# A change to a kernel

A Trainium2 kernel in Tile for eight cores. Each change is traced through the code before it is run; then its result is given, and at the end why.

## The reference

~~~python
import numpy as np
import jax
import jax.numpy as jnp
def _softmax(x, axis=-1):
    return jax.nn.softmax(x, axis=axis)
def _gelu(x):
    return jax.nn.gelu(x, approximate=True)
def _silu(x):
    return jax.nn.silu(x)
def _sigmoid(x):
    return jax.nn.sigmoid(x)
def _layernorm(x, axis=-1, eps=1e-05):
    m = jnp.mean(x, axis=axis, keepdims=True)
    v = jnp.var(x, axis=axis, keepdims=True)
    return (x - m) / jnp.sqrt(v + eps)
def _scatter_add(tgt, idx, src, axis=0):
    return tgt.at[idx].add(src)
def _segment_sum(src, seg, n):
    return jax.ops.segment_sum(src, seg, n)
kernel_name = 'mk_xattn_seq_d1_seqx_r8_24beea'
def setup_float32(seed: int=0):
    np.random.seed(seed)
    _w = jnp.asarray
    def _rec_inputs():
        import jax
        import jax.numpy as jnp
        _rk = jax.random.key(0)
        x = -0.000719 + 1.001 * jax.random.normal(jax.random.fold_in(_rk, 1), (4, 256, 160), jnp.float32)
        _lenS = 256 - jax.random.randint(jax.random.fold_in(_rk, 7), (4,), 0, max(1, 256 // 4) + 1, jnp.int32)
        _lenS2 = 1601 - jax.random.randint(jax.random.fold_in(_rk, 8), (4,), 0, max(1, 1601 // 4) + 1, jnp.int32)
        _ctx_2048P = jax.random.normal(jax.random.fold_in(_rk, 11), (4, 16, 256), jnp.float32)
        _ctx_2048c = jax.random.dirichlet(jax.random.fold_in(_rk, 511), 0.3 * jnp.ones((16,), jnp.float32), (4, 1601))
        _ctx_2048t = jnp.einsum('bsk,bkd->bsd', _ctx_2048c, _ctx_2048P)
        _ctx_2048t = _ctx_2048t * jax.lax.rsqrt(jnp.mean(jnp.square(_ctx_2048t)) + 1e-12) * 0.953939
        ctx_2048 = 0.00257118 + 0.99863 * (_ctx_2048t + 0.3 * jax.random.normal(jax.random.fold_in(_rk, 611), (4, 1601, 256), jnp.float32))
        fside_S_0 = jax.random.uniform(jax.random.fold_in(_rk, 12), (256,), jnp.float32, 0.0, 0.999706)
        return (x, ctx_2048, fside_S_0)
    x, ctx_2048, fside_S_0 = _rec_inputs()
    def _L0_xattn_setup():
        import jax, jax.numpy as jnp
        import numpy as np
        HEADS = 20
        NUM_TOKENS = 4
        IP_SCALE = 1.0
        SEM_SCALE = 0.5
        RESCALE = 1.0
        EPS = 1e-12
        def _l2norm(x, axis=-1):
            n = jnp.sqrt(jnp.sum(x * x, axis=axis, keepdims=True))
            return x / jnp.maximum(n, EPS)
        key = jax.random.key(0)
        ks = jax.random.split(key, 10)
        B, S, C = (2, 128, 160)
        T, E = (81, 256)
        inp = {'hidden_states': jax.random.normal(ks[0], (B, S, C), jnp.float32), 'encoder_hidden_states': jax.random.normal(ks[1], (B, T, E), jnp.float32), 'spatial_mask': jax.random.uniform(ks[2], (S,), jnp.float32), 'W_q': jax.random.normal(ks[3], (C, C), jnp.float32) * C ** (-0.5), 'W_k': jax.random.normal(ks[4], (E, C), jnp.float32) * E ** (-0.5), 'W_v': jax.random.normal(ks[5], (E, C), jnp.float32) * E ** (-0.5), 'W_k_ip': jax.random.normal(ks[6], (E, C), jnp.float32) * E ** (-0.5), 'W_v_ip': jax.random.normal(ks[7], (E, C), jnp.float32) * E ** (-0.5), 'W_out': jax.random.normal(ks[8], (C, C), jnp.float32) * C ** (-0.5), 'b_out': jnp.zeros((C,), jnp.float32)}
        return inp
    _L0_xattn_all = _L0_xattn_setup()
    _L0_xattn_in = {k: v for k, v in _L0_xattn_all.items() if k in ('W_q', 'W_k', 'W_v', 'W_k_ip', 'W_v_ip', 'W_out', 'b_out')}
    del _L0_xattn_all
    return {'x': x, 'ctx_2048': ctx_2048, 'fside_S_0': fside_S_0, 'L0_xattn_W_q': _L0_xattn_in['W_q'], 'L0_xattn_W_k': _L0_xattn_in['W_k'], 'L0_xattn_W_v': _L0_xattn_in['W_v'], 'L0_xattn_W_k_ip': _L0_xattn_in['W_k_ip'], 'L0_xattn_W_v_ip': _L0_xattn_in['W_v_ip'], 'L0_xattn_W_out': _L0_xattn_in['W_out'], 'L0_xattn_b_out': _L0_xattn_in['b_out']}
def reference_float32(x, ctx_2048, fside_S_0, L0_xattn_W_q, L0_xattn_W_k, L0_xattn_W_v, L0_xattn_W_k_ip, L0_xattn_W_v_ip, L0_xattn_W_out, L0_xattn_b_out):
    import jax
    import jax.numpy as jnp
    def _L0_xattn_ref(hidden_states, encoder_hidden_states, spatial_mask, W_q, W_k, W_v, W_k_ip, W_v_ip, W_out, b_out):
        import jax, jax.numpy as jnp
        import numpy as np
        HEADS = 20
        NUM_TOKENS = 4
        IP_SCALE = 1.0
        SEM_SCALE = 0.5
        RESCALE = 1.0
        EPS = 1e-12
        def _l2norm(x, axis=-1):
            n = jnp.sqrt(jnp.sum(x * x, axis=axis, keepdims=True))
            return x / jnp.maximum(n, EPS)
        B, S, C = hidden_states.shape
        H = HEADS
        Dh = C // H
        attn_scale = Dh ** (-0.5)
        residual = hidden_states
        text_ehs = encoder_hidden_states[:, :-NUM_TOKENS]
        ip_ehs = encoder_hidden_states[:, -NUM_TOKENS:]
        def heads(x):
            return x.reshape(B, -1, H, Dh).transpose(0, 2, 1, 3)
        q = heads(hidden_states @ W_q)
        k_t = heads(text_ehs @ W_k)
        v_t = heads(text_ehs @ W_v)
        scores_t = jnp.einsum('bhsd,bhtd->bhst', q, k_t) * attn_scale
        probs_t = jax.nn.softmax(scores_t, axis=-1)
        text_out = jnp.einsum('bhst,bhtd->bhsd', probs_t, v_t)
        text_out = text_out.transpose(0, 2, 1, 3).reshape(B, S, C)
        k_ip = heads(ip_ehs @ W_k_ip)
        v_ip = heads(ip_ehs @ W_v_ip)
        attn_scores = jnp.einsum('bhsd,bhnd->bhsn', q, k_ip) * attn_scale
        qsem = jnp.einsum('bhst,bte->bhse', probs_t, text_ehs)
        qsem = _l2norm(qsem)
        ip_n = _l2norm(ip_ehs)
        sem = jnp.einsum('bhse,bne->bhsn', qsem, ip_n)
        sem = jax.lax.stop_gradient(sem)
        fused = attn_scores + SEM_SCALE * sem
        probs_ip = jax.nn.softmax(fused, axis=-1)
        probs_ip = probs_ip * spatial_mask[None, None, :, None]
        ip_out = jnp.einsum('bhsn,bhnd->bhsd', probs_ip, v_ip)
        ip_out = ip_out.transpose(0, 2, 1, 3).reshape(B, S, C)
        out = text_out + IP_SCALE * ip_out
        out = out @ W_out + b_out
        out = out + residual
        return out / RESCALE
    x = _L0_xattn_ref(x, ctx_2048, fside_S_0, L0_xattn_W_q, L0_xattn_W_k, L0_xattn_W_v, L0_xattn_W_k_ip, L0_xattn_W_v_ip, L0_xattn_W_out, L0_xattn_b_out)
    return x
_drawn_inputs = setup_float32
def setup_float32(seed=0):
    import zlib
    import numpy as np
    out = dict(_drawn_inputs(seed))
    spreads = {'L0_xattn_b_out': (0.0, 0.1)}
    factors = {}
    for name, (base, spread) in spreads.items():
        noise = np.random.default_rng([zlib.crc32(name.encode()), seed]).standard_normal(out[name].shape)
        drawn = base * np.exp(spread * noise) if base else spread * noise
        out[name] = jnp.asarray(drawn.astype(out[name].dtype))
    for name, factor in factors.items():
        out[name] = (out[name] * factor).astype(out[name].dtype)
    return out
def setup_inputs():
    return {k: jnp.asarray(v).astype(jnp.bfloat16) for k, v in setup_float32(0).items()}
def reference(**inputs):
    out = reference_float32(**{k: v.astype(jnp.float32) for k, v in inputs.items()})
    return jax.tree.map(lambda v: v.astype(jnp.bfloat16), out)
~~~

## The kernel

This version passes the check below. Parts that the changes do not touch are left out, as marked.

~~~python
import numpy as np
import concourse.bass as bass
import concourse.tile as tile
from concourse import mybir
from concourse.libnrt import PhysicalAddress, get_dma_mask_from_physical, logical_to_physical_core_id
BF = mybir.dt.bfloat16
F32 = mybir.dt.float32
AF = mybir.ActivationFunctionType
OP = mybir.AluOpType
AX = mybir.AxisListType
NG, NJ = 5, 3
NQ = 3
W = 280
UW = 269
SCALE = 8.0 ** -0.5
LN_SCALE = float(2.0 ** 20)
PRE = "fffff a f a a f a f a f a 2 aaa 2 a 2 a 2 3 a 2 aaa 3 3"
POST = ("2 3 3", "3 2", "2 3 3")
LIMIT = 60.0
def input_shard_spec():
    b = ("core_a", "core_b")
    return {"x": (b, None, None), "ctx_2048": (b, None, None),
            "L0_xattn_W_q": (None, "hbm"), "L0_xattn_W_k": (None, "hbm"), "L0_xattn_W_v": (None, "hbm"),
            "L0_xattn_W_k_ip": (None, "hbm"), "L0_xattn_W_v_ip": (None, "hbm"), "L0_xattn_W_out": ("hbm", None)}
def kernel(tc, ins, outs):
    nc = tc.nc
    out = outs[0]
    x, ctx, fs = ins["x"], ins["ctx_2048"], ins["fside_S_0"]
    wq, wk, wv = ins["L0_xattn_W_q"], ins["L0_xattn_W_k"], ins["L0_xattn_W_v"]
    wki, wvi = ins["L0_xattn_W_k_ip"], ins["L0_xattn_W_v_ip"]
    wo, bo = ins["L0_xattn_W_out"], ins["L0_xattn_b_out"]
    from contextlib import ExitStack
    with ExitStack() as es:
        sb = es.enter_context(tc.tile_pool(name="sb", bufs=1))
        wk_pool = es.enter_context(tc.tile_pool(name="wkp", bufs=2))
        ps = es.enter_context(tc.tile_pool(name="ps", bufs=1, space=bass.MemoryType.PSUM))
        vcopy, acopy, pcopy = nc.vector.tensor_copy, nc.scalar.copy, nc.gpsimd.tensor_copy
        def bank(shape, dt=F32, name="bk", tag="ub"):
            return ps.tile(shape, dt, name=name, tag=tag, bufs=2)
        EC = [sb.tile([128, 12, W], BF, name=f"EC{c}") for c in range(2)]
        main = ctx[0, 0:1536, :].rearrange("(p c) e -> p c e", c=12)
        eye = sb.tile([128, 128], BF, name="eye")
        m16 = sb.tile([128, 4, 4], F32, name="m16")
        maskt = sb.tile([128, 4], F32, name="maskt")
        MK = sb.tile([128, 4, 128], BF, name="MK")
        xt = sb.tile([128, 2, 160], BF, name="xt")
        WQ = sb.tile([80, 176], BF, name="WQ")
        WK = sb.tile([128, 176], BF, name="WK")
        WVI = sb.tile([128, 2, 84], BF, name="WVI")
        WKI = sb.tile([128, 176], BF, name="WKI")
        WVP = sb.tile([128, 2, 80], BF, name="WVP")
        WOT = sb.tile([80, 160], BF, name="WOT")
        WW = sb.tile([121, 160], BF, name="WW")
        m80 = sb.tile([80, 10], F32, name="m80")
        eyeh = sb.tile([128, 128], BF, name="eyeh")
        fsb = sb.tile([128, 2], BF, name="fsb")
        tl = sb.tile([65, 256], BF, name="tl")
        ET5 = sb.tile([128, 5, W], BF, name="ET5")
        warm = sb.tile([128, 512], BF, name="warm")
        ones = sb.tile([128, 128], BF, name="ones")
        ET_ = mybir.EngineType
# ... lines 62 to 64 left out
        nc.vector.memset(warm[:], 0.0)
        nc.vector.memset(eye[:], 1.0)
        nc.vector.memset(m16[:], 1.0)
        nc.gpsimd.affine_select(eye[:], eye[:], [[-1, 128]], OP.is_equal, 0.0, base=0, channel_multiplier=1)
        nc.gpsimd.affine_select(m16[:], m16[:], [[-8, 4], [-32, 4]], OP.is_ge, 0.0, base=0, channel_multiplier=1)
        nc.gpsimd.affine_select(m16[:], m16[:], [[8, 4], [32, 4]], OP.is_ge, 0.0, base=7, channel_multiplier=-1)
        nc.vector.tensor_reduce(maskt[:], m16[:], AX.X, OP.add)
        vcopy(MK[:], maskt[:].unsqueeze(2).to_broadcast([128, 4, 128]))
        nc.sync.dma_start(out=xt[:], in_=x[0, :, :].rearrange("(i b k) c -> k i b c", b=2, k=2))
        nc.scalar.dma_start(out=EC[0][:, 0:4, 8:264], in_=main[:, 0:4, :])
        nc.gpsimd.dma_start(out=tl[:], in_=ctx[0, 1536:1601, :])
# ... lines 76 to 80 left out
        for j in range(2):
            nc.sync.dma_start(out=ET5[64 * j:64 * j + 64, :, 8:264],
                              in_=ctx[0, 1536:1600, :].unsqueeze(1).to_broadcast([64, 5, 256]))
        nc.sync.dma_start(out=EC[1][:, :, 8:264], in_=main[:, :, :])
        for k in range(2):
            nc.sync.dma_start(out=fsb[64 * k:64 * k + 64], in_=fs[:].rearrange("(i b k) -> k i b", b=2, k=2)[k])
        nc.sync.dma_start(out=WW[120:121, :], in_=bo[:].rearrange("(a c) -> a c", a=1))
        nc.sync.dma_start(out=WKI[:, 0:160], in_=wki[:, :].rearrange("(p a) c -> p (a c)", a=2))
        nc.sync.dma_start(out=WVP[:], in_=wvi[:, :].rearrange("(p a) c -> p a c", a=2))
        nc.sync.dma_start(out=WOT[:], in_=wo[:, :])
        nc.sync.dma_start(out=WW[40:120, :], in_=wo[:, :])
        nc.vector.memset(WQ[:, 160:176], 0.0)
        nc.vector.memset(WK[:, 160:176], 0.0)
# ... lines 94 to 98 left out
        nc.gpsimd.memset(m80[:], 1.0)
        nc.gpsimd.affine_select(m80[:], m80[:], [[-8, 10]], OP.is_ge, 0.0, base=0, channel_multiplier=1)
        nc.gpsimd.affine_select(m80[:], m80[:], [[8, 10]], OP.is_ge, 0.0, base=7, channel_multiplier=-1)
        nc.gpsimd.tensor_scalar(eyeh[:], eye[:], 0.5, None, OP.mult)
        lnb = sb.tile([128, 2], F32, name="lnb")
        nc.gpsimd.memset(lnb[:, 0:1], 1e-30)
        nc.gpsimd.memset(lnb[:, 1:2], float(0.5 * np.log(LN_SCALE)))
        def rsqrt(ap):
            nc.scalar.activation(ap, ap, AF.Ln, scale=LN_SCALE, bias=lnb[:, 0:1])
            nc.scalar.activation(ap, ap, AF.Exp, scale=-0.5, bias=lnb[:, 1:2])
        wps = bank([128, 512], F32, "wps", "ua")
        def warmup(k, n):
            for _ in range(k):
                nc.tensor.matmul(wps[:, 0:n], warm[:, 0:128], warm[:, 0:n], start=True, stop=True)
        xT = sb.tile([80, 2, 256], BF, name="xT")
        QR = sb.tile([128, NQ, 256], BF, name="QR")
        QB = [sb.tile([128, 4, 128], BF, name=f"QB_{g}") for g in range(NG)]
        ETs = [sb.tile([128, 2, 4, 128], BF, name=f"ET_{s}") for s in range(NJ)]
        KG = sb.tile([128, NQ, NJ, 128], BF, name="KG")
        VT = sb.tile([128, 12, 84], BF, name="VT")
        def qquads(lo, hi, q_ps, copy=vcopy):
            for q in range(lo, hi):
                for a in range(2):
                    for r in range(4):
                        nc.tensor.matmul(q_ps[32 * r:32 * r + 32, q - lo, :], WQ[:, 80 * a + 32 * q:80 * a + 32 * q + 32],
                                         xT[:, a, :], start=(a == 0), stop=(a == 1), tile_position=(0, 32 * r),
                                         skip_group_check=True)
            return lambda: copy(QR[:, lo:hi, :], q_ps)
        def qmask(g):
            q, m = g // 2, 2 * (g % 2)
            for j in range(2):
                nc.vector.tensor_scalar(QB[g][:].rearrange("p (b j) s -> p b j s", b=2)[:, :, j],
                                        QR[:, q, :].rearrange("p (b s) -> p b s", b=2), maskt[:, m + j:m + j + 1], None, OP.mult)
        def transposes(s, tps, engs, halves=(0, 1)):
            for eh in halves:
                for c in range(4):
                    nc.tensor.transpose(tps[eh][:, c, :], EC[0][:, 4 * s + c, 8:264].rearrange("p (e a) -> p a e", a=2)[:, eh, :], eye[:])
            for eh in halves:
                if engs[eh]:
                    engs[eh](ETs[s][:, eh], tps[eh])
        def kproj(s, q0, q1, copy, tag):
            kp = bank([128, q1 - q0, 128], F32, "kp", tag)
            for q in range(q0, q1):
                for eh in range(2):
                    for r in range(4):
                        nc.tensor.matmul(kp[32 * r:32 * r + 32, q - q0, :], WK[:, 80 * eh + 32 * q:80 * eh + 32 * q + 32],
                                         ETs[s][:, eh, r, :], start=(eh == 0), stop=(eh == 1),
                                         tile_position=(0, 32 * r), skip_group_check=True)
            return lambda: copy(KG[:, q0:q1, s, :], kp[:])
        def slots(e, c0, c1):
            ap = EC[e][:, c0:c1, :]
            return bass.AP(tensor=ap.tensor, offset=ap.offset, ap=[ap.ap[0], [W, c1 - c0], [UW, 2], [1, 8]])
        def vproj(c0, tag):
            vp = bank([128, 2, 84], F32, "vp", tag)
            for i in range(2):
                c = c0 + i
                for eh in range(2):
                    nc.tensor.matmul(vp[:, i, :], ETs[c // 4][:, eh, c % 4, :], WVI[:, eh, :],
                                     start=(eh == 0), stop=(eh == 1))
            def evac():
                vcopy(VT[:, c0:c0 + 2, :], vp[:])
                fill_v(0, c0, c0 + 2)
                fill_ip(0, c0, c0 + 2)
            return evac
        def fill_v(g, c0=0, c1=12):
            pcopy(slots(g % 2, c0, c1), VT[:, c0:c1, 16 * g:16 * g + 16].rearrange("p c (k d) -> p c k d", k=2))
        def fill_ip(c, c0=0, c1=12):
            pcopy(EC[c][:, c0:c1, 265:269], VT[:, c0:c1, 80:84])
        PT, PTT, UB = {}, {}, {}
        def scores(g, s):
            sc = ps.tile([128, 4, 512], F32, name="sc", tag="sc", bufs=1)
            for r in range(4):
                nc.tensor.matmul(sc[:, r, :], KG[32 * r:32 * r + 32, g // 2, s, :],
                                 QB[g][32 * r:32 * r + 32].rearrange("p h s -> p (h s)"),
                                 start=True, stop=True, tile_position=(32 * r, 0))
            pt = wk_pool.tile([128, 4, 4, 128], BF, name="pt", tag="pt", bufs=7)
            nc.scalar.activation(pt[:].rearrange("p r h s -> p r (h s)"), sc[:], AF.Exp, scale=SCALE)
            PT[g, s] = pt
        def ubank(g, j):
            if (g, j) in UB:
                return UB[g, j], False
            UB[g, j] = bank([128, 512], F32, f"ub{j}", "ua" if j < 2 else "ub")
            return UB[g, j], True
        def umain(g, s, heads, stop=False):
            for j in heads:
                ub, first = ubank(g, j)
                e = EC[g % 2]
                o = 0 if j % 2 == 0 else 8
                for c in range(4):
                    nc.tensor.matmul(ub[:, 0:UW], PT[g, s][:, c, j, :], e[:, 4 * s + c, o:o + UW],
                                     start=(first and c == 0), stop=(stop and c == 3))
        def utail(g, heads, stops=()):
            first = {u: ubank(g, u)[1] for u in heads}
            for u in heads:
                j, bk = u % 2, u // 2
                nc.tensor.matmul(UB[g, u][:, 0:UW], PTT["t"][64 * j:64 * j + 61, g, 128 * bk:128 * bk + 128],
                                 ET5[64 * j:64 * j + 61, g, 8 * j:8 * j + UW],
                                 start=first[u], stop=u in stops, tile_position=(64 * j, 0))
# ... lines 197 to 210 left out
        ETT = sb.tile([128, 2, 65], BF, name="ETT")
# ... lines 212 to 231 left out
        def tails():
            sc = ps.tile([128, 4, 512], F32, name="sc", tag="sc", bufs=1)
            for g in range(NG):
                r, m = g % 4, 2 * (g % 2)
                nc.tensor.matmul(sc[:, r, 256 * (g // 4):256 * (g // 4) + 256],
                                 KTB[32 * r:32 * r + 32, g // 2, m:m + 2].rearrange("p j t -> p (j t)"),
                                 QR[32 * r:32 * r + 32, g // 2, :],
                                 start=True, stop=True, tile_position=(32 * r, 0))
            ptt = sb.tile([128, NG, 256], BF, name="ptt")
            nc.scalar.activation(ptt[:, 0:4], sc[:, :, 0:256], AF.Exp, scale=SCALE)
            nc.scalar.activation(ptt[:, 4], sc[:, 0, 256:512], AF.Exp, scale=SCALE)
            PTT["t"] = ptt
        KTS = sb.tile([128, NQ, 64], BF, name="KTS")
        KTB = sb.tile([128, NQ, 4, 64], BF, name="KTB")
        VTT = sb.tile([128, 80], BF, name="VTT")
# ... lines 247 to 275 left out
        KB = sb.tile([32, NQ, 4, 4], BF, name="KB")
        VB = sb.tile([80, 10, 4], BF, name="VB")
        SIP = sb.tile([128, 2, 12, 4], F32, name="SIP")
        Y = sb.tile([128, 2, 121], BF, name="Y")
        ipn = sb.tile([128, 4], F32, name="ipn")
        ipm = sb.tile([128, 4], F32, name="ipm")
        SIN = sb.tile([128, 2, 2, 4], F32, name="SIN")
        sq = sb.tile([128, 2, 4], BF, name="sq")
        nc.gpsimd.memset(Y[:, :, 120:121], 0.5)
        nc.gpsimd.tensor_tensor(sq[:], ETT[:, :, 61:65], ETT[:, :, 61:65], OP.mult)
        fsf = sb.tile([128, 2], F32, name="fsf")
# ... lines 287 to 307 left out
        def ip_setup2():
            (b,) = ipb
            sip = b[:, 64:160]
            for bk in range(2):
                for q in range(NQ):
                    nc.tensor.matmul(sip[:, 48 * bk + 16 * q:48 * bk + 16 * q + 16], QR[0:32, q, 128 * bk:128 * bk + 128],
                                     KB[:, q].rearrange("p j n -> p (j n)"), start=True, stop=True, skip_group_check=True)
            nc.vector.tensor_scalar(SIP[:].rearrange("p b h n -> p (b h n)"), sip, SCALE, None, OP.mult)
        def vo_setup():
            b = bank([128, 512], F32, "vo")
            nc.tensor.matmul(b[0:40, 0:160], VB[:].rearrange("p h n -> p (h n)"), WOT[:], start=True, stop=True)
            vcopy(WW[0:40, :], b[0:40, 0:160])
        kmx = sb.tile([128, NQ], F32, name="kmx")
        ktm = sb.tile([128, NQ], F32, name="ktm")
        qmx = sb.tile([128, NQ], F32, name="qmx")
        zz = sb.tile([128, NQ, 16], BF, name="zz")
        flag = sb.tile([1, 1], mybir.dt.int32, name="flag")
        def kbound(q):
            nc.vector.tensor_reduce(kmx[:, q:q + 1], KG[:, q].rearrange("p s t -> p (s t)"), AX.X, OP.max,
                                    apply_absolute_value=True)
        def qbound():
            nc.vector.tensor_reduce(ktm[:], KTS[:], AX.X, OP.max, apply_absolute_value=True)
            nc.vector.tensor_reduce(qmx[:], QR[:], AX.X, OP.max, apply_absolute_value=True)
        def bound():
            nc.vector.tensor_tensor(kmx[:], kmx[:], ktm[:], OP.max)
            nc.vector.tensor_tensor(kmx[:], kmx[:], qmx[:], OP.mult)
            nc.vector.tensor_tensor(zz[:], kmx[:].unsqueeze(2).to_broadcast([128, NQ, 16]),
                                    m16[:].rearrange("p j r -> p (j r)").unsqueeze(1).to_broadcast([128, NQ, 16]), OP.mult)
        def bound2():
            bd = bank([1, 40], F32, "bd", "ub")
            nc.tensor.matmul(bd[:], ones[:, 0:1], zz[:].rearrange("p q n -> p (q n)")[:, 0:40], start=True, stop=True)
            bm = sb.tile([1, 1], F32, name="bm")
            nc.vector.tensor_reduce(bm[:], bd[:], AX.X, OP.max)
            nc.vector.tensor_scalar(flag[:], bm[:], 4.0 * LIMIT / SCALE, None, OP.is_gt)
        US = {}
        def ucopy(g, pr):
            if pr == 0:
                US[g] = wk_pool.tile([128, 2, 1064], F32, name="us", tag="us", bufs=2)
            for j in (2 * pr, 2 * pr + 1):
                b = (j % 2) * UW
                vcopy(US[g][:, pr, b:b + UW], UB[g, j][:, 0:UW])
        def phase(*gens):
            gens = list(gens)
            while gens:
                for z in list(gens):
                    if next(z, 1):
                        gens.remove(z)
        def finalize(g, split=False):
# ... lines 356 to 360 left out
            rz = wk_pool.tile([128, 2, 2], F32, name="rz", tag="rz")
            nsq = wk_pool.tile([128, 2, 2], F32, name="nsq", tag="nsq")
            f = wk_pool.tile([128, 2, 2], F32, name="f", tag="f")
            fu = wk_pool.tile([128, 4, 4], F32, name="fu", tag="fu")
            mx = wk_pool.tile([128, 4], F32, name="mx", tag="mx")
            zi = wk_pool.tile([128, 4], F32, name="zi", tag="zi")
            f4 = fu[:].rearrange("p (a b) n -> p a b n", a=2)
            z4 = zi[:].rearrange("p (a b) -> p a b", a=2)
            if not split:
                nc.vector.reciprocal(rz[:], zv)
                yield 0
            for u in range(4):
                a, b = u // 2, u % 2
                if split and b == 0:
                    nc.vector.reciprocal(rz[:, a], zv[:, a])
                    yield 0
                junk = wk_pool.tile([128, 256], BF, name="junk", tag="junk", bufs=4)
                e0 = 8 if b == 0 else UW
                ev = us[:, a, e0:e0 + 256]
                if split and u == 2:
                    nc.scalar.activation(junk[:], ev, AF.Square, scale=rz[:, a, b:b + 1], accum_out=f[:, a, b:b + 1])
                else:
                    nc.vector.scalar_tensor_tensor(junk[:], ev, rz[:, a, b:b + 1], ev, OP.mult, OP.mult,
                                                   accum_out=nsq[:, a, b:b + 1])
                    yield int(split and u == 1)
            for lo, hi in ((0, 2), (3, 4)) if split else ((0, 4),):
                fl, nl, rl = (t[:].rearrange("p a b -> p (a b)")[:, lo:hi] for t in (f, nsq, rz))
                nc.vector.tensor_tensor(fl, nl, rl, OP.mult)
                yield 0
            nc.vector.tensor_tensor(Y[:, :, 40 + 16 * g:56 + 16 * g].rearrange("p a (b d) -> p a b d", b=2), vv,
                                    rz[:].unsqueeze(3).to_broadcast([128, 2, 2, 8]), OP.mult)
            yield 0
            nc.vector.tensor_tensor(f4, ipv, ipn[:].unsqueeze(1).unsqueeze(1).to_broadcast([128, 2, 2, 4]), OP.mult)
            yield 1
            rsqrt(f[:])
            nc.vector.scalar_tensor_tensor(f[:], f[:], 1e12, rz[:], OP.min, OP.mult)
            yield 0
            nc.vector.tensor_tensor(f4, f4, f[:].unsqueeze(3).to_broadcast([128, 2, 2, 4]), OP.mult)
            yield 0
            nc.vector.tensor_tensor(f4, f4, SIP[:, :, 2 * g:2 * g + 2], OP.add)
            yield 0
            nc.vector.tensor_reduce(mx[:], fu[:], AX.X, OP.max)
            yield 0
            nc.vector.tensor_tensor(fu[:], fu[:], mx[:].unsqueeze(2).to_broadcast([128, 4, 4]), OP.subtract)
            if split:
                nc.scalar.activation(fu[:], fu[:], AF.Exp)
            yield 1
            if not split:
                nc.scalar.activation(fu[:], fu[:], AF.Exp)
            nc.vector.tensor_reduce(zi[:], fu[:], AX.X, OP.add)
            yield 0
            nc.vector.reciprocal(zi[:], zi[:])
            yield 0
            nc.vector.tensor_tensor(z4, z4, fsf[:].unsqueeze(2).to_broadcast([128, 2, 2]), OP.mult)
            yield 0
            nc.vector.tensor_tensor(Y[:, :, 8 * g:8 * g + 8].rearrange("p a (b n) -> p a b n", b=2), f4,
                                    z4.unsqueeze(3).to_broadcast([128, 2, 2, 4]), OP.mult)
            yield 1
        def small():
            return [wk_pool.tile([128, n], F32, name=nm, tag=nm, bufs=5) for nm, n in (("st", 8), ("wl", 4), ("ful", 4))]
        def finalize_last(g, u, tiles):
            st, w, fu = tiles
            bk, h = u // 2, 2 * g + u % 2
            nsq, rz, nm, zi = (st[:, i:i + 1] for i in range(4))
            ub = UB[g, u]
            e0, zc, vc = (8, 264, 0) if u % 2 == 0 else (0, 256, 261)
            vs = ub[:, vc:vc + 8]
            junk = wk_pool.tile([128, 256], BF, name="junkl", tag="junkl", bufs=2)
            nc.vector.reciprocal(rz, ub[:, zc:zc + 1])
            nc.scalar.activation(junk[:], ub[:, e0:e0 + 256], AF.Square, scale=rz, accum_out=nsq)
            rsqrt(nsq)
            yield 0
            nc.vector.scalar_tensor_tensor(w[:], ub[:, zc + 1:zc + 5], rz, ipm[:], OP.mult, OP.mult)
            yield 0
            nc.vector.tensor_scalar(Y[:, bk, 40 + 8 * h:48 + 8 * h], vs, rz, None, OP.mult)
            yield 1
            nc.vector.scalar_tensor_tensor(w[:], nsq.to_broadcast([128, 4]), 1e12, w[:], OP.min, OP.mult)
            yield 0
            yield 0
            nc.vector.tensor_tensor_reduce(fu[:], w[:], SIN[:, bk, u % 2, :], 1.0, 3e38, OP.add, OP.min, nm)
            nc.scalar.activation(fu[:], fu[:], AF.Exp, scale=-1.0, bias=nm, accum_out=zi)
            yield 1
            nc.vector.reciprocal(zi, zi)
            yield 0
            nc.vector.tensor_scalar(Y[:, bk, 4 * h:4 * h + 4], fu[:], zi, fsf[:, bk:bk + 1], OP.mult, OP.mult)
            yield 1
        def finalize_pair(g):
            rz, nsq, f, mx = (wk_pool.tile([128, 2], F32, name=nm, tag=nm) for nm in ("prz", "pnq", "pf", "pmx"))
            fu = wk_pool.tile([128, 2, 4], F32, name="pfu", tag="pfu")
            for u, (e0, zc) in enumerate(((8, 264), (0, 256))):
                junk = wk_pool.tile([128, 256], BF, name="junkl", tag="junkl", bufs=2)
                nc.vector.reciprocal(rz[:, u:u + 1], UB[g, u][:, zc:zc + 1])
                nc.scalar.activation(junk[:], UB[g, u][:, e0:e0 + 256], AF.Square, scale=rz[:, u:u + 1],
                                     accum_out=nsq[:, u:u + 1])
                if u:
                    rsqrt(nsq[:])
                yield 0
            for u, zc in enumerate((264, 256)):
                nc.vector.scalar_tensor_tensor(fu[:, u], UB[g, u][:, zc + 1:zc + 5], rz[:, u:u + 1], ipn[:], OP.mult, OP.mult)
                yield 0
            for u, vc in enumerate((0, 261)):
                h = 2 * g + u
                nc.vector.tensor_scalar(Y[:, 0, 40 + 8 * h:48 + 8 * h], UB[g, u][:, vc:vc + 8], rz[:, u:u + 1], None, OP.mult)
                yield 0
            b24 = [128, 2, 4]
            nc.vector.tensor_scalar(f[:], nsq[:], 1e12, None, OP.min)
            yield 0
            nc.vector.tensor_tensor(fu[:], fu[:], f[:].unsqueeze(2).to_broadcast(b24), OP.mult)
            yield 0
            nc.vector.tensor_tensor(fu[:], fu[:], SIP[:, 0, 2 * g:2 * g + 2], OP.add)
            yield 0
            nc.vector.tensor_reduce(mx[:], fu[:], AX.X, OP.max)
            yield 0
            nc.vector.tensor_tensor(fu[:], fu[:], mx[:].unsqueeze(2).to_broadcast(b24), OP.subtract)
            nc.scalar.activation(fu[:], fu[:], AF.Exp)
            yield 0
            nc.vector.tensor_reduce(mx[:], fu[:], AX.X, OP.add)
            yield 0
            nc.vector.reciprocal(mx[:], mx[:])
            yield 0
            nc.vector.tensor_scalar(mx[:], mx[:], fsf[:, 0:1], None, OP.mult)
            yield 0
            nc.vector.tensor_tensor(Y[:, 0, 8 * g:8 * g + 8].rearrange("p (b n) -> p b n", b=2), fu[:],
                                    mx[:].unsqueeze(2).to_broadcast(b24), OP.mult)
            yield 1
        A, B = (0, 1), (2, 3)
        every = [sb.tile([128, 2, 2, 320], BF, name=f"every{b}") for b in range(2)]
        total = [sb.tile([128, 2, 320], BF, name=f"total{b}") for b in range(2)]
        mine = [sb.tile([64, 2, 160], BF, name=f"mine{b}") for b in range(2)]
        umain(0, 0, B)
        scores(1, 0)
        utail(0, A, A)
        ucopy(0, 0)
        kbound(0)
        kbound(1)
        umain(0, 1, B)
        umain(0, 2, (2,))
# ... lines 498 to 503 left out
        place = {1: {"0A1": (1, 2), "0B1": (2, 0), "2A0": (2, 1)},
                 2: {"0A0": (2, 2), "0B0": (3, 0), "1B1": (3, 1), "2B1": (3, 2)},
                 3: {"1A1": (4, 0), "1B0": (4, 1), "2B0": (4, 2)}}
        fz = None
        for g in range(1, NG - 1):
            def block(j, units, stop=False):
                for u in units:
                    umain(g, j, (u,), stop)
                    at = place[g].get(f"{j}{'AABB'[u]}{u % 2}")
                    if at:
                        scores(*at)
# ... lines 515 to 520 left out
            if g == 1:
                rsqrt(ipn[:])
            if g > 1:
                phase(fz)
# ... lines 525 to 535 left out
            if g == 2:
                nc.gpsimd.tensor_scalar(ipm[:], ipn[:], -1.0, None, OP.mult)
                nc.gpsimd.tensor_scalar(SIN[:], SIP[:, :, 8:10], -1.0, None, OP.mult)
                for e in every:
                    nc.gpsimd.memset(e[:], 0.0)
# ... lines 541 to 544 left out
            block(1, B)
            block(2, A, True)
            ucopy(g, 0)
            if g == NG - 2:
                new = finalize(g, True)
                phase(fz, new)
            block(2, B, True)
            ucopy(g, 1)
            if g + 2 < NG:
# ... lines 554 to 559 left out
        umain(g, 1, A)
        utail(g, A + B)
        umain(g, 2, A, True)
        for s in range(NJ):
            umain(g, s, (2,), s == 2)
        for s in range(NJ):
            umain(g, s, (3,), s == 2)
        gens = dict(f=fz, a=finalize_pair(g), **{str(u): finalize_last(g, u, tiles[u]) for u in (2, 3)})
        def steps(seq):
            for ch in seq.replace(" ", ""):
                next(gens[ch])
        phase(fz, old)
        steps(PRE)
        big = nc.values_load(flag[0:1, 0:1], min_val=0, max_val=1)
        with tc.If(big > 0, preferred_fallthrough_block=True):
            KGF = sb.tile([128, 20, 448], BF, name="KGF")
            QBF = sb.tile([128, 20, 128], BF, name="QBF")
            VTF = sb.tile([128, 13, 2, 80], BF, name="VTF")
            qi = sb.tile([128, 128], BF, name="qi")
            ki = sb.tile([128, 448], BF, name="ki")
            P = sb.tile([128, 4, 384], BF, name="P")
            Pt = sb.tile([128, 64], BF, name="Pt")
            PF = sb.tile([128, 13, 128], BF, name="PF")
            rzf = sb.tile([128, 20], F32, name="rzf")
            nf = sb.tile([128, 20], F32, name="nf")
            mf = sb.tile([128, 20], F32, name="mf")
            wf = sb.tile([128, 20, 4], F32, name="wf")
            vf = sb.tile([128, 20, 8], F32, name="vf")
            kf = KGF[:].rearrange("p (b h) t -> p b h t", b=2)
            for q in range(NQ):
                n = min(4, 10 - 4 * q)
                for out_, in_ in ((kf[:, :, 4 * q:4 * q + n, 0:384], KG[:, q].rearrange("p s t -> p (s t)")),
                                  (kf[:, :, 4 * q:4 * q + n, 384:448], KTS[:, q, :])):
                    vcopy(out_, in_.unsqueeze(1).unsqueeze(1).to_broadcast([128, 2, n, in_.shape[-1]]))
            for g in range(NG):
                vcopy(QBF[:].rearrange("p (b h) t -> p b h t", b=2)[:, :, 2 * g:2 * g + 2],
                      QB[g][:].rearrange("p (b j) t -> p b j t", b=2))
            vcopy(VTF[:, 0:12], VT[:, :, 0:80].unsqueeze(2).to_broadcast([128, 12, 2, 80]))
            vcopy(VTF[:, 12], VTT[:].unsqueeze(1).to_broadcast([128, 2, 80]))
            nc.vector.memset(Pt[:], 0.0)
            with tc.For_i(0, 20, 1) as i:
# ... lines 601 to 604 left out
                sc = ps.tile([128, 4, 512], F32, name="scf", tag="sc", bufs=1)
                for r in range(4):
                    nc.tensor.matmul(sc[:, r, 0:445], qi[32 * r:32 * r + 32], ki[32 * r:32 * r + 32, 0:445],
                                     start=True, stop=True, tile_position=(32 * r, 0))
                nm = wk_pool.tile([128, 1], F32, name="nmf", tag="nmf")
                nc.vector.tensor_reduce(nm[:], sc[:, :, 0:445], AX.XY, OP.max, negate=True)
                nc.vector.tensor_scalar(nm[:], nm[:], SCALE, None, OP.mult)
                nc.scalar.activation(P[:], sc[:, :, 0:384], AF.Exp, scale=SCALE, bias=nm[:])
                nc.scalar.activation(Pt[:, 0:61], sc[:, 0, 384:445], AF.Exp, scale=SCALE, bias=nm[:])
                pp = ps.tile([128, 4, 1024], BF, name="pp", tag="sc", bufs=1)
                for c in range(12):
                    nc.tensor.transpose(pp[:, c // 4, 128 * (c % 4):128 * (c % 4) + 128],
                                        P[:, c % 4, 128 * (c // 4):128 * (c // 4) + 128], eye[:])
                nc.tensor.transpose(pp[0:64, 3, 0:128], Pt[:], eye[:])
                acopy(PF[:, 0:12, :].rearrange("p (b c) s -> p b (c s)", b=3), pp[:, 0:3, 0:512])
                acopy(PF[0:64, 12, :], pp[0:64, 3, 0:128])
                ue = bank([128, 512], F32, "ue", "ua")
                for c in range(13):
                    n = 128 if c < 12 else 61
                    nc.tensor.matmul(ue[:, 0:UW], PF[0:n, c, :], EC[0][:, c, 0:UW] if c < 12 else ET5[0:n, 0, 0:UW],
                                     start=(c == 0), stop=(c == 12))
                rz = wk_pool.tile([128, 1], F32, name="rzi", tag="rzi")
                nq = wk_pool.tile([128, 1], F32, name="nqi", tag="nqi")
                junk = wk_pool.tile([128, 256], BF, name="junkl", tag="junkl", bufs=2)
                nc.vector.reciprocal(rz[:], ue[:, 264:265])
                nc.scalar.activation(junk[:], ue[:, 8:264], AF.Square, scale=rz[:], accum_out=nq[:])
                vcopy(rzf[:, bass.ds(i, 1)], rz[:])
                vcopy(nf[:, bass.ds(i, 1)], nq[:])
                nc.vector.scalar_tensor_tensor(wf[:].rearrange("p i n -> p (i n)")[:, bass.ds(i * 4, 4)], ue[:, 265:269],
                                               rz[:], ipn[:], OP.mult, OP.mult)
                nc.vector.tensor_scalar(vf[:].rearrange("p i d -> p (i d)")[:, bass.ds(i * 8, 8)], ue[:, 0:8],
                                        rz[:], None, OP.mult)
            rsqrt(nf[:])
            nc.vector.tensor_scalar(nf[:], nf[:], 1e12, None, OP.min)
            vcopy(tiles[3][0][:, 0:1], nf[:, 19:20])
            nc.vector.tensor_scalar(tiles[3][1][:], wf[:, 19], -1.0, None, OP.mult)
            b20 = [128, 20, 4]
            nc.vector.tensor_tensor(wf[:], wf[:], nf[:].unsqueeze(2).to_broadcast(b20), OP.mult)
            nc.vector.tensor_scalar(tiles[2][1][:], wf[:, 18], -1.0, None, OP.mult)
            nc.vector.tensor_tensor(wf[:].rearrange("p (b h) n -> p b h n", b=2), wf[:].rearrange("p (b h) n -> p b h n", b=2),
                                    SIP[:, :, 0:10], OP.add)
            nc.vector.tensor_reduce(mf[:], wf[:], AX.X, OP.max)
            nc.vector.tensor_tensor(wf[:], wf[:], mf[:].unsqueeze(2).to_broadcast(b20), OP.subtract)
            nc.scalar.activation(wf[:], wf[:], AF.Exp)
            nc.vector.tensor_reduce(mf[:], wf[:], AX.X, OP.add)
            nc.vector.reciprocal(mf[:], mf[:])
            for bk in range(2):
                h = slice(10 * bk, 10 * bk + 10)
                nc.vector.tensor_scalar(mf[:, h], mf[:, h], fsf[:, bk:bk + 1], None, OP.mult)
                nc.vector.tensor_tensor(Y[:, bk, 0:40].rearrange("p (h n) -> p h n", n=4), wf[:, h],
                                        mf[:, h].unsqueeze(2).to_broadcast([128, 10, 4]), OP.mult)
                vcopy(Y[:, bk, 40:120].rearrange("p (h d) -> p h d", d=8), vf[:, h])
        yT = sb.tile([121, 2, 128], BF, name="yT")
        fin = ps.tile([128, 4, 512], F32, name="fin", tag="sc", bufs=1)
        yT_ps = [fin[0:121, 3, 0:64].bitcast(BF), bank([121, 128], BF, "yt", "ua")[:]]
        o_ps = [[fin[0:64, 1 + k, 0:160] for k in range(2)], [bank([64, 160], F32, "o10", "ua")[:], fin[0:64, 0, 0:160]]]
        def base(bk):
            for k in range(2):
                nc.tensor.matmul(o_ps[bk][k], eyeh[:, 64 * k:64 * k + 64], xt[:, bk, :], start=True, stop=False)
        def project(bk):
            for k in range(2):
                nc.tensor.matmul(o_ps[bk][k], yT[:, bk, 64 * k:64 * k + 64], WW[:], start=False, stop=True)
        base(0)
        base(1)
        steps(POST[0])
        nc.tensor.transpose(yT_ps[0], Y[:, 0, :], eye[:])
        steps(POST[1])
        vcopy(yT[:, 0, :], yT_ps[0])
        project(0)
        steps(POST[2])
        nc.tensor.transpose(yT_ps[1], Y[:, 1, :], eye[:])
        vcopy(yT[:, 1, :], yT_ps[1])
        for k in range(2):
            acopy(mine[0][:, k, :], o_ps[0][k])
        project(1)
        for k in range(2):
            (vcopy, acopy)[k](mine[1][:, k, :], o_ps[1][k])
        with tc.collective(replica_groups=[list(range(8))], shared_outs=[e[:] for e in every], sems=2) as cc:
            for bk in range(2):
                for arm in tc.SwitchCoreId([ET_.Pool]):
                    def core(r):
                        return logical_to_physical_core_id(arm.logical - arm.logical % 8 + r, arm.node_id_4, trn_type="TRN2")
                    rank, root = arm.logical % 8, core(0)
                    pa = PhysicalAddress.from_phys(root, node_id=arm.node_id_4)
                    p0 = 64 * (rank // 2 % 2)
                    cc.remote_dma(every[bk][p0:p0 + 64, rank // 4, rank % 2, :], mine[bk][:].rearrange("p k o -> p (k o)"),
                                  remote_sem=cc.sems[bk], pid=pa.pnc, routing_id=pa.rid,
                                  dma_engine_mask=get_dma_mask_from_physical(arm.pa.phys, root))
                    if rank == 0:
                        cc.wait_inc(cc.sems[bk], sum(bin(get_dma_mask_from_physical(core(r), root)).count("1")
                                                     for r in range(8)), acquire=[every[bk][:]])
        for bk in range(2):
            for hb in range(2):
                nc.vector.tensor_tensor(total[bk][:, hb, :], every[bk][:, hb, 0, :], every[bk][:, hb, 1, :], OP.add)
                (nc.sync, nc.scalar)[hb].dma_start(
                    out=out[2 * hb:2 * hb + 2, :, :].rearrange("b (i t k) o -> t (b i) (k o)", t=2, k=2)[bk],
                    in_=total[bk][:, hb, :])
        order.close()
~~~

## The check

Each version is built for the chip and then run in the instruction-level simulator with its race detector on. The run must end, and the outputs must be finite and agree with the reference within bounds. A version can fail by a data race, a semaphore race, a deadlock, NaN or inf, wrong values, a read of memory that it has not written, or a refusal by the build. The simulator fills memory that was never written with NaN and refuses most reads of bytes that still belong to an earlier tile. Tile gives a tile its slot at its first write; tiles of one tag take their slots in the order in which the code first writes them, while other ready work may be reordered; a deadlock over slots is found when the kernel is built.

## Change 1, to the kernel above

~~~diff
--- before.py
+++ after.py
@@ -14,8 +14,8 @@
 UW = 269
 SCALE = 8.0 ** -0.5
 LN_SCALE = float(2.0 ** 20)
-PRE = "fffff a f a a f a f a f a 2 aaa 2 a 2 a 2 3 a 2 aaa 3 3"
-POST = ("2 3 3", "3 2", "2 3 3")
+PRE = ("fffff a f aa f a f a f a 2 aaaa 2 2 3 aaa 2", "2 33")
+POST = ("2 3 3 3", "2 2 3 3")
 LIMIT = 60.0
 def input_shard_spec():
     b = ("core_a", "core_b")
@@ -445,7 +445,8 @@
             nc.vector.tensor_scalar(Y[:, bk, 4 * h:4 * h + 4], fu[:], zi, fsf[:, bk:bk + 1], OP.mult, OP.mult)
             yield 1
         def finalize_pair(g):
-            rz, nsq, f, mx = (wk_pool.tile([128, 2], F32, name=nm, tag=nm) for nm in ("prz", "pnq", "pf", "pmx"))
+            rz, nsq, nm, zi = (wk_pool.tile([128, 2], F32, name=nm, tag=nm) for nm in ("prz", "pnq", "pnm", "pzi"))
+            w = wk_pool.tile([128, 2, 4], F32, name="pw", tag="pw")
             fu = wk_pool.tile([128, 2, 4], F32, name="pfu", tag="pfu")
             for u, (e0, zc) in enumerate(((8, 264), (0, 256))):
                 junk = wk_pool.tile([128, 256], BF, name="junkl", tag="junkl", bufs=2)
@@ -456,33 +457,25 @@
                     rsqrt(nsq[:])
                 yield 0
             for u, zc in enumerate((264, 256)):
-                nc.vector.scalar_tensor_tensor(fu[:, u], UB[g, u][:, zc + 1:zc + 5], rz[:, u:u + 1], ipn[:], OP.mult, OP.mult)
+                nc.vector.scalar_tensor_tensor(w[:, u], UB[g, u][:, zc + 1:zc + 5], rz[:, u:u + 1], ipm[:], OP.mult, OP.mult)
                 yield 0
             for u, vc in enumerate((0, 261)):
                 h = 2 * g + u
                 nc.vector.tensor_scalar(Y[:, 0, 40 + 8 * h:48 + 8 * h], UB[g, u][:, vc:vc + 8], rz[:, u:u + 1], None, OP.mult)
                 yield 0
-            b24 = [128, 2, 4]
-            nc.vector.tensor_scalar(f[:], nsq[:], 1e12, None, OP.min)
-            yield 0
-            nc.vector.tensor_tensor(fu[:], fu[:], f[:].unsqueeze(2).to_broadcast(b24), OP.mult)
-            yield 0
-            nc.vector.tensor_tensor(fu[:], fu[:], SIP[:, 0, 2 * g:2 * g + 2], OP.add)
-            yield 0
-            nc.vector.tensor_reduce(mx[:], fu[:], AX.X, OP.max)
-            yield 0
-            nc.vector.tensor_tensor(fu[:], fu[:], mx[:].unsqueeze(2).to_broadcast(b24), OP.subtract)
-            nc.scalar.activation(fu[:], fu[:], AF.Exp)
-            yield 0
-            nc.vector.tensor_reduce(mx[:], fu[:], AX.X, OP.add)
-            yield 0
-            nc.vector.reciprocal(mx[:], mx[:])
-            yield 0
-            nc.vector.tensor_scalar(mx[:], mx[:], fsf[:, 0:1], None, OP.mult)
-            yield 0
-            nc.vector.tensor_tensor(Y[:, 0, 8 * g:8 * g + 8].rearrange("p (b n) -> p b n", b=2), fu[:],
-                                    mx[:].unsqueeze(2).to_broadcast(b24), OP.mult)
-            yield 1
+            for u in range(2):
+                nc.vector.scalar_tensor_tensor(w[:, u], nsq[:, u:u + 1].to_broadcast([128, 4]), 1e12, w[:, u], OP.min, OP.mult)
+                yield 0
+            for u in range(2):
+                nc.vector.tensor_tensor_reduce(fu[:, u], w[:, u], SIN[:, 0, u, :], 1.0, 3e38, OP.add, OP.min, nm[:, u:u + 1])
+                nc.scalar.activation(fu[:, u], fu[:, u], AF.Exp, scale=-1.0, bias=nm[:, u:u + 1], accum_out=zi[:, u:u + 1])
+                yield 0
+            nc.vector.reciprocal(zi[:], zi[:])
+            yield 0
+            for u in range(2):
+                h = 2 * g + u
+                nc.vector.tensor_scalar(Y[:, 0, 4 * h:4 * h + 4], fu[:, u], zi[:, u:u + 1], fsf[:, 0:1], OP.mult, OP.mult)
+                yield 0
         A, B = (0, 1), (2, 3)
         every = [sb.tile([128, 2, 2, 320], BF, name=f"every{b}") for b in range(2)]
         total = [sb.tile([128, 2, 320], BF, name=f"total{b}") for b in range(2)]
@@ -569,7 +562,21 @@
             for ch in seq.replace(" ", ""):
                 next(gens[ch])
         phase(fz, old)
-        steps(PRE)
+        steps(PRE[0])
+        yT = sb.tile([121, 2, 128], BF, name="yT")
+        yT0 = bank([121, 128], BF, "yt0", "ua")
+        o0 = bank([64, 2, 160], F32, "o0", "ua")
+        def block0():
+            nc.tensor.transpose(yT0[:], Y[:, 0, :], eye[:])
+            for k in range(2):
+                nc.tensor.matmul(o0[:, k, :], eyeh[:, 64 * k:64 * k + 64], xt[:, 0, :], start=True, stop=False,
+                                 skip_group_check=True)
+            acopy(yT[:, 0, :], yT0[:])
+            for k in range(2):
+                nc.tensor.matmul(o0[:, k, :], yT[:, 0, 64 * k:64 * k + 64], WW[:], start=False, stop=True,
+                                 skip_group_check=True)
+        steps(PRE[1])
+        block0()
         big = nc.values_load(flag[0:1, 0:1], min_val=0, max_val=1)
         with tc.If(big > 0, preferred_fallthrough_block=True):
             KGF = sb.tile([128, 20, 448], BF, name="KGF")
@@ -618,7 +625,7 @@
                 nc.tensor.transpose(pp[0:64, 3, 0:128], Pt[:], eye[:])
                 acopy(PF[:, 0:12, :].rearrange("p (b c) s -> p b (c s)", b=3), pp[:, 0:3, 0:512])
                 acopy(PF[0:64, 12, :], pp[0:64, 3, 0:128])
-                ue = bank([128, 512], F32, "ue", "ua")
+                ue = bank([128, 512], F32, "ue", "ub")
                 for c in range(13):
                     n = 128 if c < 12 else 61
                     nc.tensor.matmul(ue[:, 0:UW], PF[0:n, c, :], EC[0][:, c, 0:UW] if c < 12 else ET5[0:n, 0, 0:UW],
@@ -654,31 +661,21 @@
                 nc.vector.tensor_tensor(Y[:, bk, 0:40].rearrange("p (h n) -> p h n", n=4), wf[:, h],
                                         mf[:, h].unsqueeze(2).to_broadcast([128, 10, 4]), OP.mult)
                 vcopy(Y[:, bk, 40:120].rearrange("p (h d) -> p h d", d=8), vf[:, h])
-        yT = sb.tile([121, 2, 128], BF, name="yT")
+            block0()
         fin = ps.tile([128, 4, 512], F32, name="fin", tag="sc", bufs=1)
-        yT_ps = [fin[0:121, 3, 0:64].bitcast(BF), bank([121, 128], BF, "yt", "ua")[:]]
-        o_ps = [[fin[0:64, 1 + k, 0:160] for k in range(2)], [bank([64, 160], F32, "o10", "ua")[:], fin[0:64, 0, 0:160]]]
-        def base(bk):
-            for k in range(2):
-                nc.tensor.matmul(o_ps[bk][k], eyeh[:, 64 * k:64 * k + 64], xt[:, bk, :], start=True, stop=False)
-        def project(bk):
-            for k in range(2):
-                nc.tensor.matmul(o_ps[bk][k], yT[:, bk, 64 * k:64 * k + 64], WW[:], start=False, stop=True)
-        base(0)
-        base(1)
+        yT1 = bank([121, 128], BF, "yt1", "ub")
+        o1 = [fin[0:64, k, 0:160] for k in range(2)]
+        for k in range(2):
+            nc.tensor.matmul(o1[k], eyeh[:, 64 * k:64 * k + 64], xt[:, 1, :], start=True, stop=False)
         steps(POST[0])
-        nc.tensor.transpose(yT_ps[0], Y[:, 0, :], eye[:])
+        acopy(mine[0][:], o0[:])
         steps(POST[1])
-        vcopy(yT[:, 0, :], yT_ps[0])
-        project(0)
-        steps(POST[2])
-        nc.tensor.transpose(yT_ps[1], Y[:, 1, :], eye[:])
-        vcopy(yT[:, 1, :], yT_ps[1])
+        nc.tensor.transpose(yT1[:], Y[:, 1, :], eye[:])
+        vcopy(yT[:, 1, :], yT1[:])
         for k in range(2):
-            acopy(mine[0][:, k, :], o_ps[0][k])
-        project(1)
+            nc.tensor.matmul(o1[k], yT[:, 1, 64 * k:64 * k + 64], WW[:], start=False, stop=True)
         for k in range(2):
-            (vcopy, acopy)[k](mine[1][:, k, :], o_ps[1][k])
+            (vcopy, acopy)[k](mine[1][:, k, :], o1[k])
         with tc.collective(replica_groups=[list(range(8))], shared_outs=[e[:] for e in every], sems=2) as cc:
             for bk in range(2):
                 for arm in tc.SwitchCoreId([ET_.Pool]):
~~~

### Trace

**Step 1. The hunks.**
- `PRE`/`POST`: `PRE` becomes a pair of strings and `POST` has two strings. They order the generators `f`, `a`, `2`, `3`.
- `finalize_pair`: new tiles `pnm`, `pzi`, `pw`; reads `ipm` and `SIN`, not `ipn` and `SIP`; writes `Y[:, 0]`.
- After `phase(fz, old)`: `yT` moves up, `yT0` and `o0` are new banks of tag `ua`, and `block0` transposes, projects and sums block 0 before the `If`.
- `ue` moves from tag `ua` to `ub`.
- `block0()` is repeated inside the `If`.
- Tail: `fin` holds only `o1` in its banks 0 and 1, `yT1` uses tag `ub`, `mine[0]` is copied from `o0`.

**Step 2. Do the generators still reach their ends in time?**
The new `finalize_pair` yields 2 + 2 + 2 + 2 + 2 + 1 + 2 = 13 times. `PRE[0]` has `a` 1 + 2 + 1 + 1 + 1 + 4 + 3 = 13 times, so the last `Y` write is emitted and no `next` runs past the end. `f` is called 5 + 4 = 9 times, as before.
`finalize_last` yields 8 times. `2` is called 4 + 1 before the `If`, then 1 + 2, making 8. `3` is called 1 + 2 before, then 3 + 2, making 8. The counts fit.

**Step 3. Does the fallback find the generators where it expects them?**
It stores an unmultiplied `w` in `tiles[3][1]` and a multiplied one in `tiles[2][1]`. At the `If`, `3` has made 3 steps, so its min-multiply is still to come. `2` has made 5, and its multiply was step 4. Both agree.

**Step 4. The algebra of `finalize_pair`.**
`ipm` is `ipn` times -1.0, and `SIN` is `SIP[:, :, 8:10]` times -1.0. Both are written in the `g == 2` trip. The pair is used with g = 4, so heads 8 and 9 match `SIN[:, 0, u, :]`.
The reduce gives `fu` = -fused and `nm` = min(-fused) = -max. Then `Exp` with `scale=-1.0, bias=nm` gives exp(fused - max), with its sum in `zi`. `zi` columns 0 and 1 are both written before `reciprocal(zi[:], zi[:])`. The final `tensor_scalar` multiplies by 1/sum and by `fsf[:, 0:1]`. The values are right, and the operands have the forms `finalize_last` uses, here in SBUF.

**Step 5. Could tag `ua` deadlock?**
`ua` has two slots, last held by `UB[4,0]` and `UB[4,1]`. `finalize_pair` reads them only in its first six steps (square, `w`, V columns), all inside `PRE[0]`. `yT0` and `o0` are first written after that, in `block0()`, so both slots can be released.
`o0` is held until `acopy(mine[0][:], o0[:])`, past the `If`. Would `ue` in the loop block on it? `ue` now takes tag `ub`. `UB[4,2]` and `UB[4,3]` are last read in the third steps of `2` and `3`, before the `If`. `yT1` takes `ub` afterwards. No printed line makes a cycle.

**Step 6. Is `Y[:, 0, :]` complete at the transpose?**
Columns for heads 8 and 9 come from `a`, which is finished. Heads 6 and 7 come from `f`, whose last two stages are 5 + 4 = 9 yields, all called. Column 120 was set by the memset. `2` and `3` write only `Y[:, 1]`. The fallback rewrites `Y` and calls `block0` again, and its transpose and `start=True` matmuls begin afresh. `yT0` has 128 two-byte elements per partition, an even unit-step run, so the packed transpose write lands in place.

**Step 7. The accumulation in `o0`.**
`o0 = bank([64, 2, 160], F32, "o0", "ua")` takes 2 × 160 × 4 = 1280 bytes per partition, so both halves lie in one 2 KiB bank. Before the change, block 0 used `fin[0:64, 1 + k, 0:160]`, one bank for each k.
The TensorE sequence on that bank is:
- base k = 0, `start=True, stop=False`: columns 0–159 receive 0.5·x, and their bits are set.
- base k = 1, `start=True, stop=False`: columns 160–319 receive 0.5·x.
- project k = 0, `start=False`.
- project k = 1, `start=False`.

Does the second `start=True` touch the first half? Both outputs start at partition 0 and cover 64 partitions, quadrants 0 and 1. "PSUM — Partial Sum Buffer" in the Trainium skill states that a first matmul clears the written bits of the whole bank in every quadrant it writes, leaving the data alone. Thus base k = 1 clears the bits of columns 0–159 and sets only 160–319.
Project k = 0 then meets clear bits and overwrites: columns 0–159 hold the projection alone, and 0.5·x is gone. Project k = 1 meets set bits and adds correctly. TensorE matmuls complete in program order, and both start matmuls are emitted before either projection. Waiting on `yT` delays the projections only.

**Step 8. Does anything save or stop it?**
`skip_group_check=True` is on all four matmuls, so the group check is not what stops this. The `If` copy of `block0` repeats the same four matmuls. `qquads`, `kproj` and `vproj` close each group before opening the next in the same bank and quadrant, while `sip` uses single matmuls, so none of them has two groups open at once.
`acopy(mine[0][:], o0[:])` carries the loss onward. `mine[0][:, 0, :]` goes to `every[0]`, and `total[0]` adds two cores' parts. Each part lacks its half of the residual, so the k = 0 rows of block 0 lose x whole. With x of spread about 1, a quarter of the output rows are off by about 1. The overwritten values are finite.

**Step 9. The remaining tail.**
`o1` has k = 0 in `fin` bank 0 and k = 1 in bank 1, so its two groups do not clear each other. `yT1` lies in another tile. `mine[0]` and `o0` both have shape [64, 2, 160]. Both `mine` tiles are filled before `tc.collective`. The extra SBUF is a few small tiles. `finalize` and the sections around the last trip are partly left out, and the fault of step 7 does not rest on them.

**Step 10. Weighing.**
Generator counts, slots and the rewritten softmax hold. One fault remains: two open groups with `start=True` in the single bank of `o0`. It is certain on every schedule, since TensorE order is fixed, and it raises no error by itself. The forecast is a build and run that finish, with finite outputs missing the residual on the k = 0 rows of block 0.

Verdict before the run: it gives wrong values (chance of passing: 4 in 100).

### Result

The version gave wrong values.

~~~text
AssertionError: relative error 3.966262e-01 > 2e-2
assert 0.39662622385032076 < 0.02
~~~

## Trying a fix

Step 7 found this fault: the relative error 3.966262e-01 against 2e-2 fits the residual lost from `o0[:, 0, :]`. This repair lets only the k = 0 base matmul clear the shared bank, so that k = 1 overwrites its clear columns and both projections add.

~~~diff
--- before.py
+++ after.py
@@ -570,5 +570,5 @@
             nc.tensor.transpose(yT0[:], Y[:, 0, :], eye[:])
             for k in range(2):
-                nc.tensor.matmul(o0[:, k, :], eyeh[:, 64 * k:64 * k + 64], xt[:, 0, :], start=True, stop=False,
+                nc.tensor.matmul(o0[:, k, :], eyeh[:, 64 * k:64 * k + 64], xt[:, 0, :], start=(k == 0), stop=False,
                                  skip_group_check=True)
             acopy(yT[:, 0, :], yT0[:])
~~~

The k = 0 base matmul clears the bank in quadrants 0 and 1. The k = 1 base finds clear bits in columns 160 to 319, overwrites and sets them, leaving the first half's bits set. Both projections then add, in the `If` copy too. The patch now relies on k = 0 running before k = 1; both become ready together and are written in that order. Slots and sizes stay the same. A second wrong value hidden by the first is the remaining risk. Chance of passing: 91 in 100.

The patched version passed the check.

The pass agrees with the cause: with one clearing start, both projections add. The patch cures the fault and gives up nothing of the change; the base matmuls stay ahead of `acopy(yT[:, 0, :], yT0[:])`. The right order of the two base matmuls rests on their order in the TensorE queue, and `skip_group_check=True` stays on them. No run shows that the `block0()` inside the `If` executed, and the patched version was not run on a chip.

## Why change 1 failed

The deciding rule is in "PSUM — Partial Sum Buffer" of the Trainium skill: a first matmul clears the written bits, not the data, of the whole bank in the quadrants it writes. Before the change, block 0 had each k in its own bank (`fin[0:64, 1 + k, 0:160]`), so a second start could not reach the first group.

On a chip. By the silicon measurements on that page, trn2 would lose the residual too, with no error raised; not run.

The trace in hindsight. Step 7 decided it: two groups open at once in the bank of `o0`, with the second start clearing the first's bits. Step 8 rightly added that with `skip_group_check=True` on all four matmuls the group check would not stop it, and that a quarter of the rows is hit.

The recount agrees: `a` 13 steps, `f` 9, `2` 5 + 3 = 8, `3` 3 + 5 = 8, and 1280 bytes for `o0`.

The patched version keeps the generator order, the `ua`/`ub` slots, the `ue` move and the rewritten `finalize_pair`, so its pass supports steps 2, 4, 5 and 9 in the simulator, and step 6 outside the `If`. The run took one input set; whether the `If` body executed is not shown, so step 3 and what step 6 says of the fallback rest on the code alone. `finalize` and the last trip were partly left out, and the finding did not rest on them.

To carry over. When outputs that had their own PSUM banks are packed into one, list the `start` and `stop` flags in issue order for each bank and quadrant: a second `start=True` before the first group's last matmul makes that group overwrite its partial sum, and under `skip_group_check=True` the group check cannot be counted on to object.
